# A change to a kernel

A Trainium2 kernel in raw Bass. Each change is traced through the code before it is run; then its result is given, and at the end why.

## The inputs

The reference program's inputs, by name, type and shape:

~~~text
x: float32 [100000, 32]
src: int32 [25000]
dst: int32 [25000]
edge_attr_10: float32 [25000, 10]
edge_attr_3: float32 [25000, 3]
edge_weight: float32 [25000]
L0_gnn_W1: float32 [10, 16]
L0_gnn_W2: float32 [16, 896]
L1_gnn_Wq: float32 [4, 32, 32]
L1_gnn_Wk: float32 [4, 32, 32]
L1_gnn_Wv: float32 [4, 32, 32]
L1_gnn_Wout: float32 [32, 32]
~~~

## The kernel

This version passes the check below. Parts that the changes do not touch are left out, as marked.

~~~python
import numpy as np
import concourse.bass as bass
from concourse import mybir
from contextlib import ExitStack
F32 = mybir.dt.float32
I32 = mybir.dt.int32
BF16 = mybir.dt.bfloat16
F16 = mybir.dt.float16
ALU = mybir.AluOpType
ACT = mybir.ActivationFunctionType
AX = mybir.AxisListType.X
P = 128
FEAT = 32
EMB = 10
HID = 16
MOUT = 8
HEADS = 4
EPS = 1e-5
TANH_GAIN = 1.593
PW_S = 0.17677669529663687
PW_V = 0.25
BIG = float(1 << 20)
FAR = 1.0e30
def build_gnn(nc, x, src, dst, attr10, attr3, weight, W1, W2, Wq, Wk, Wv, Wout, out):
    N = x.shape[0]
    E = src.shape[0]
    GA = 7
    T = -(-E // P)
    T = -(-T // (4 * GA)) * (4 * GA)
    TAIL = E - (P - 1) * T
    NG = T // GA
    SC = 4 * MOUT
    VU = 2 * MOUT
    OG = 3 * MOUT
    OUTS = 2 * OG
    ROW = FEAT + MOUT
    NR = 2 * GA
    SLOTS = 6
    UNITS = 5
    KU = SLOTS * VU
    TACT = 3
    NDV = GA - 1
    CH = 7
    NCH = UNITS * GA // CH
    RPP = N // P
    DR = -(-RPP // NG)
    ND = NG
    DLAST = RPP - (ND - 1) * DR
    DREM = N - P * RPP
    assert 0 < TAIL <= T and T % GA == 0 and 0 < DLAST < DR and DREM <= P and HEADS == 4
    assert N <= 4 * 25600 and UNITS * GA == CH * NCH
    HALF = T // 2
    CT = 14
    NCHUNK = T // CT
    PAIRS = CT // 2
    BTILES = 2 * CT
    NB = T // BTILES
    assert NB * BTILES == T and HALF <= P and 2 * T <= 512
    NONE_ROW = P * T
    rs = nc.dram_tensor("run_sums", [P * T + 1, FEAT], F32, kind="Internal").ap()
    src_cols = nc.dram_tensor("src_by_columns", [T, P], F32, kind="Internal").ap()
    ROUNDS1 = [n for n in range(1, NG) if n % 2 == 0][:12]
    D1 = len(ROUNDS1)
    slice_of_round = {n: d for d, n in enumerate(ROUNDS1)}
    GROUPS2 = [g for g in range(3, NG) if g % 3 != 2][:ND - D1]
    assert len(GROUPS2) == ND - D1
    slice_of_group = {g: D1 + i for i, g in enumerate(GROUPS2)}
    ctx = ExitStack()
    with ctx:
        def sb(name, shape, dt=F32):
            return ctx.enter_context(nc.sbuf_tensor(name, shape, dt))
        def pb(name, cols=512):
            return ctx.enter_context(nc.psum_tensor(name, [P, cols], F32))
        def sem(name):
            return ctx.enter_context(nc.semaphore(name))
        def part(area, at, *dims, parts=P):
            n = int(np.prod(dims))
            v = area[0:parts, at:at + n]
            names = "abcd"[:len(dims)]
            return v.rearrange(f"p ({' '.join(names)}) -> p {' '.join(names)}", **dict(zip(names, dims))) \
                if len(dims) > 1 else v
        idx_s = sb("src_index", [P, T], I32)
        idx_d = sb("dst_index", [P, T], I32)
        ridx = sb("sum_row_index", [P, T], I32)
        sidx = sb("scatter_index", [P, T], I32)
        fixidx = sb("fix_index", [P, 1], I32)
        rowidx = sb("first_row_index", [P, 1], I32)
        dstf = sb("dstf", [P, T])
        same = sb("same", [P, T + 1])
        same_far = sb("same_far", [P, T + 1])
        first_run = sb("first_run", [P, T])
        last_run = sb("last_run", [P, T])
        is_last = sb("is_last", [P, T])
        holds = sb("holds", [P, T])
        edge_i = sb("edge_i", [P, 2], I32)
        edge_f = sb("edge_f", [P, 2])
        crossing = sb("crossing", [P, 3, FEAT])
        first_dst = sb("first_dst", [P, 1])
        row_base = sb("row_base", [P, 1], I32)
        row_basef = sb("row_basef", [P, 2])
        xs = sb("x_rows", [P, T, 2, FEAT])
        run = sb("run", [P, T, FEAT])
        agg = sb("agg_or_stacks", [P, T * FEAT])
        h1d_area = sb("h1d_or_products", [P, T * FEAT])
        run_flat = run[:, :, :].rearrange("p t f -> p (t f)")
        aggr = part(agg, 0, T, FEAT)
        h1d = part(h1d_area, 0, T, FEAT)
        at = 0
        stack = part(agg, at, SLOTS * NR * ROW // 2).bitcast(BF16).rearrange("p (n s c) -> p n s c", s=SLOTS, c=VU)
        at += SLOTS * NR * ROW // 2
        stackT = [part(agg, at, UNITS * GA * P // 2, parts=KU).bitcast(BF16).rearrange("c (u e) -> c u e", e=P),
                  sb("stack_turned", [KU, UNITS * GA, P], BF16)]
        at += UNITS * GA * P // 2
        cen = part(agg, at, NR, FEAT)
        at += NR * FEAT
        sqr = part(agg, at, NR, FEAT)
        at += NR * FEAT
        hrow = part(agg, at, GA, UNITS, VU)
        at += NR * ROW
        rest = part(agg, at, UNITS * GA, VU)
        at += NR * ROW
        vprod = part(agg, at, GA, VU, 3)
        at += NR * MOUT * 3
        assert at <= T * FEAT
        hflat = hrow.rearrange("p t u c -> p (t u) c")
# ... lines 126 to 195 left out
        ust = sb("ust", [P, FEAT])
        stat = sb("stat", [P, 4, NR])
        stat_b = sb("stat_b", [P, 2, 4, GA])
        stat_d = sb("stat_d", [P, 4, T])
# ... lines 200 to 225 left out
        src_turned = part(run_flat, at, 2, P, parts=HALF)
        at += 2 * P
        v3 = part(run_flat, at, T, 3)
        at += 3 * T
        length2 = part(run_flat, at, T)
        at += T
        length = part(run_flat, at, T)
        at += T
        wqk = part(run_flat, at, 3, FEAT)
        at += 3 * FEAT
        wqkvT = part(run_flat, at, 3, P, parts=FEAT)
        at += 3 * P
        wout = part(run_flat, at, FEAT, parts=FEAT)
        at += FEAT
        gu = part(run_flat, at, 2, P, parts=FEAT)
        at += 2 * P
        assert at <= T * FEAT
        at = 0
        w2s = part(h1d_area, at, HID, OG, parts=SC)
        at += HID * OG
        w2d = part(h1d_area, at, HID, MOUT, parts=VU)
        at += HID * MOUT
        w2e = part(h1d_area, at, HID, MOUT, parts=VU)
        at += HID * MOUT
        w2v = part(h1d_area, at, HID, MOUT, parts=VU)
        at += HID * MOUT
        w2s_rest = part(h1d_area, at, HID, OG, parts=SC)
        at += HID * OG
        w2v_rest = part(h1d_area, at, HID, MOUT, parts=VU)
        at += HID * MOUT
        w2s_part = part(h1d_area, at, 3 * HID * OG // 2, parts=SC).bitcast(BF16).rearrange(
            "p (a j o) -> p a j o", a=3, o=OG)
        at += 3 * HID * OG // 2
        w2v_part = part(h1d_area, at, 3 * HID * MOUT // 2, parts=VU).bitcast(BF16).rearrange(
            "p (a j o) -> p a j o", a=3, o=MOUT)
        at += 3 * HID * MOUT // 2
        zero_row = part(h1d_area, at, FEAT, parts=1)
        at += FEAT
        assert at <= 2 * GA * HID * OG
        small = pb("small")
        turn = [pb("turnA"), pb("turnB")]
        tens = [pb("tens0", 1024), pb("tens1", 1024)]
        sums = pb("sums")
        outs = sums[:, 0:GA * OUTS].rearrange("p (t o) -> p t o", o=OUTS)
        parts_of = small[:, 384:384 + 2 * BTILES].rearrange("p (b t) -> p b t", b=2)
        s_pad = sem("edge_list_pads_set")
        s_padf = sem("feature_pads_set")
        s_dst = sem("dst_loaded")
        s_src = sem("src_loaded")
        s_prev = sem("dst_before_loaded")
        s_borders = sem("borders_loaded")
        s_feat = sem("edge_features_loaded")
        s_wz = sem("weight_buffers_zeroed")
        s_wl = sem("weights_loaded")
        s_w2p = sem("w2_parts_ready")
        s_w2 = sem("w2_stacks_loaded")
        s_wT = sem("attention_weights_turned")
        s_wTs = sem("turned_weights_on_sbuf")
        s_gps = sem("folded_weights_ready")
        s_gsb = sem("folded_weights_on_sbuf")
        s_gbd = sem("block_weights_loaded")
        s_flags = sem("partition_flags_ready")
        s_id0 = sem("identity_zeroed")
        s_id = sem("identity_ready")
        s_base = sem("row_bases_ready")
        s_vsq = sem("vector_norms_summed")
        s_vstd = sem("vector_norms_ready")
        s_cross = sem("crossing_flags_ready")
        s_crossT = sem("crossing_flags_turned")
        s_idx = sem("dst_index_ready")
        s_srcf = sem("src_as_floats")
        s_srcT = sem("src_turned")
        s_srcS = sem("turned_src_on_sbuf")
        s_srcD = sem("turned_src_in_dram")
        s_zero = sem("zero_row_ready")
        s_zeroD = sem("zero_row_in_dram")
        s_free0 = sem("prologue_buffers_free")
        s_gath = [sem(f"rows_gathered{g}") for g in range(NG)]
        s_cen = sem("centred")
        s_sq = sem("squared")
        s_pos = sem("positive_parts_ready")
        s_var = sem("variance_summed")
        s_std = sem("deviation_ready")
        s_h = sem("normalized_rows_ready")
        s_hi = sem("first_parts_ready")
        s_r1 = sem("first_rests_ready")
        s_mid = sem("second_parts_ready")
        s_lo = sem("stacks_ready")
        s_turn = sem("units_turned")
        s_turned = sem("turned_units_on_sbuf")
        s_tens = sem("tensor_product_ready")
        s_tfree = sem("tensor_product_read_by_vector")
        s_tact = sem("tensor_product_read_by_scalar")
        s_half = sem("first_tiles_halved")
        s_sumA = sem("first_tiles_summed")
        s_sumB = sem("outputs_summed")
        s_vmix = sem("outputs_read_by_vector")
        s_tanh = sem("gates_ready")
        s_same = sem("segment_flags_spread")
        s_run = sem("running_sums_ready")
        s_runc = sem("running_sums_kept")
        s_rs = sem("running_sums_in_dram")
        s_embT = sem("emb_turned")
        s_embS = sem("emb_on_sbuf")
        s_hps = sem("hidden_product_ready")
        s_hid = sem("hidden_ready")
        s_xl = [sem("dense_rows_loaded0"), sem("dense_rows_loaded1")]
        s_dcen = sem("dense_centred")
        s_dsq = sem("dense_squared")
        s_dvar = sem("dense_variance_summed")
        s_dstd = sem("dense_deviation_ready")
        s_ddone = sem("dense_rows_ready")
        s_dout = sem("dense_rows_stored")
        s_firsts = sem("first_run_sums_gathered")
        s_ends = sem("segment_ends_ready")
        s_endT = sem("segment_ends_turned")
        s_carT = sem("carries_scanned")
        s_car = sem("carries_ready")
        s_fix = sem("fix_rows_ready")
        s_fixd = sem("fix_rows_scattered")
        s_back = sem("running_sums_reloaded")
        s_vb = sem("src_spread")
        s_S = sem("steps_ready")
        s_diff = sem("differences_ready")
        s_cnt = sem("counts_ready")
        s_ridx = sem("sum_rows_found")
        s_dc = sem("dst_centred")
        s_dq = sem("dst_squared")
        s_dv = sem("dst_variance_summed")
        s_dd = sem("dst_deviation_ready")
        s_h1d = sem("dst_h_ready")
        s_bc = sem("src_centred")
        s_bq = sem("src_squared")
        s_bv = sem("src_variance_summed")
        s_bd = sem("src_deviation_ready")
        s_hdT = sem("dst_rows_turned")
        s_hdS = sem("turned_dst_rows_on_sbuf")
        s_q = sem("query_ready")
        s_qfree = sem("query_read")
        s_sm = sem("max_subtracted")
        s_e = sem("exponentials_ready")
        s_z = sem("weighted_rows_ready")
        s_zT = sem("weighted_rows_turned")
        s_zS = sem("turned_weighted_rows_on_sbuf")
        s_y = sem("edge_outputs_ready")
        s_yread = sem("edge_outputs_read")
        s_yflag = sem("output_flags_spread")
        s_yfree = sem("output_flags_used")
        s_orow = sem("output_rows_ready")
        s_osc = sem("output_rows_scattered")
        block = ctx.enter_context(nc.Block())
        def pieces_of(n):
            return ((0, 112), (112, n))
        def edge_loads(eng, dest, source, s):
            w = 1 if len(source.shape) == 1 else source.shape[1]
            flat = source if w == 1 else source.rearrange("e c -> (e c)")
            for a, b in pieces_of(P - 1):
                v = flat[a * T * w:b * T * w].rearrange("(p n) -> p n", p=b - a)
                eng.dma_start(dest[a:b, 0:T * w], v).then_inc(s, 16)
            v = flat[(P - 1) * T * w:E * w].rearrange("(p n) -> p n", p=1)
            eng.dma_start(dest[P - 1:P, 0:TAIL * w], v).then_inc(s, 16)
        def cols(ap, g, n=GA):
            return ap[:, g * n:(g + 1) * n]
        def spread(ap, axis, dims):
            full = [slice(None)] * (len(ap.shape) + 1)
            full[axis] = None
            return ap[tuple(full)].to_broadcast(dims)
        def tile_read(t):
            g, r = divmod(t, GA)
            if r == TACT:
                return None, g + 1
            return NDV * g + (r if r < TACT else r - 1) + 1, None
        N_LOADS = 2 * 3 + 2 + GA + 3 + 1
        N_STACKS = 3 * SLOTS
# ... lines 400 to 419 left out
            for place, which in enumerate((0, 0, 1, 1, 2, 0)):
                rows = slice(place * VU, (place + 1) * VU)
                for u in range(2):
                    sp.dma_start(w_s[rows, u, :, :], w2s_part[u * VU:(u + 1) * VU, which]).then_inc(s_w2, 16)
                sp.dma_start(w_v[rows, :, :], w2v_part[:, which]).then_inc(s_w2, 16)
            xrows = x[0:P * RPP, :].rearrange("(p r) f -> p (r f)", p=P)
            orows = out[0:P * RPP, :].rearrange("(p r) f -> p (r f)", p=P)
            def rows_of(d):
                return DLAST if d == ND - 1 else DR
            def load(d):
                n = rows_of(d)
                sp.dma_start(xin[:, d % 2, 0:n, :].rearrange("p r f -> p (r f)"),
                             xrows[:, d * DR * FEAT:(d * DR + n) * FEAT]).then_inc(s_xl[d % 2], 16)
                if d == ND - 1:
                    sp.dma_start(xin[0:DREM, d % 2, DLAST, :], x[P * RPP:N, :]).then_inc(s_xl[d % 2], 16)
            def store(d):
                n = rows_of(d)
                sp.wait_ge(s_ddone, d + 1)
                sp.dma_start(orows[:, d * DR * FEAT:(d * DR + n) * FEAT],
                             xin[:, d % 2, 0:n, :].rearrange("p r f -> p (r f)")).then_inc(s_dout, 16)
                if d == ND - 1:
                    sp.dma_start(out[P * RPP:N, :], xin[0:DREM, d % 2, DLAST, :]).then_inc(s_dout, 16)
            def reload(d):
                if d < ND:
                    sp.wait_ge(s_dout, 16 * (d - 1))
                    load(d)
            load(0)
            load(1)
            sp.wait_ge(s_zero, 1)
            sp.dma_start(rs[NONE_ROW:NONE_ROW + 1, :], zero_row).then_inc(s_zeroD, 16)
            sp.wait_ge(s_srcS, 1)
            for a in range(2):
                sp.dma_start(src_cols[a * HALF:(a + 1) * HALF, :], src_turned[:, a, :]).then_inc(s_srcD, 16)
            sp.wait_ge(s_srcD, 32)
            def spread_src(c):
                sp.dma_start(vb[:, :], src_cols[c * CT:(c + 1) * CT, :].rearrange("(o t) e -> o (t e)", o=1)
                             .to_broadcast([P, CT * P])).then_inc(s_vb, 16)
            spread_src(0)
            for g in range(NG):
                if g in slice_of_round:
                    d = slice_of_round[g]
                    store(d)
                    reload(d + 2)
                sp.wait_ge(s_runc, g + 1)
                sp.dma_start(cols(rs_rows, g), cols(run, g)).then_inc(s_rs, 16)
            chunk = 1
            for c in range(1, 5):
                sp.wait_ge(s_S, c)
                sp.wait_ge(s_diff, PAIRS * c)
                spread_src(c)
                if c == 1:
                    sp.wait_ge(s_fixd, 16)
                    sp.dma_start(run[:, :, :], rs_rows).then_inc(s_back, 16)
                chunk = c + 1
            for g in range(NG):
                if g in slice_of_group:
                    d = slice_of_group[g]
                    store(d)
                    reload(d + 2)
                if g % 2 == 1 and chunk < NCHUNK:
                    sp.wait_ge(s_S, chunk)
                    sp.wait_ge(s_diff, PAIRS * chunk)
                    spread_src(chunk)
                    chunk += 1
            assert chunk == NCHUNK
            sp.wait_ge(s_dout, 16 * (ND + 1))
        @block.gpsimd
        def _(pool):
            nc.gpsimd.memset(ident[:], 0.0).then_inc(s_id0, 1)
            nc.gpsimd.iota(row_base[:], [[0, 1]], base=0, channel_multiplier=T).then_inc(s_base, 1)
            pool.wait_ge(s_id0, 1)
            nc.gpsimd.affine_select(out=ident[:], in_=ident[:], compare_op=ALU.not_equal, fill=1.0, base=0,
                                    pattern=[[-1, P]], channel_multiplier=1).then_inc(s_id, 1)
            pool.wait_ge(s_id, 1)
            nc.gpsimd.tensor_copy(identb[:], ident[:]).then_inc(s_id, 1)
            pool.wait_ge(s_src, 16 * 3)
            pool.wait_ge(s_idx, 1)
            for t in range(T):
                for side, idx in enumerate((idx_s, idx_d)):
                    nc.gpsimd.indirect_dma_start(
                        xs[:, t, side, :], None, x, bass.IndirectOffsetOnAxis(ap=idx[:, t:t + 1], axis=0)
                    ).then_inc(s_gath[t // GA], 16)
            pool.wait_ge(s_rs, 16 * NG)
            nc.gpsimd.indirect_dma_start(
                ends[:, 1, :], None, rs, bass.IndirectOffsetOnAxis(ap=rowidx[:, 0:1], axis=0)
            ).then_inc(s_firsts, 16)
            pool.wait_ge(s_fix, 1)
            nc.gpsimd.indirect_dma_start(
                rs, bass.IndirectOffsetOnAxis(ap=rowidx[:, 0:1], axis=0), fixrow[:], None
            ).then_inc(s_fixd, 16)
            pool.wait_ge(s_fixd, 16)
            pool.wait_ge(s_zeroD, 16)
            for t in range(T):
                if t % BTILES == 0:
                    pool.wait_ge(s_ridx, t // BTILES + 1)
                nc.gpsimd.indirect_dma_start(
                    aggr[:, t, :], None, rs, bass.IndirectOffsetOnAxis(ap=ridx[:, t:t + 1], axis=0)
                ).then_inc(s_gath[t // GA], 16)
            pool.wait_ge(s_dout, 16 * (ND + 1))
            for t in range(T):
                if t % GA == 0:
                    pool.wait_ge(s_orow, t // GA + 1)
                nc.gpsimd.indirect_dma_start(
                    out, bass.IndirectOffsetOnAxis(ap=sidx[:, t:t + 1], axis=0), aggr[:, t, :], None,
                    bounds_check=N - 1, oob_is_err=False
                ).then_inc(s_osc, 16)
            pool.wait_ge(s_fix, 2)
            nc.gpsimd.indirect_dma_start(
                out, bass.IndirectOffsetOnAxis(ap=fixidx[:, 0:1], axis=0), fixrow[:], None,
                bounds_check=N - 1, oob_is_err=False
            ).then_inc(s_osc, 16)
            pool.wait_ge(s_osc, 16 * (T + 1))
        @block.scalar
        def _(act):
            act.wait_ge(s_wz, 1)
            loads = []
            def load(dest, source):
                act.dma_start(dest, source).then_inc(s_wl, 16)
                loads.append(1)
            w2_rows = W2.rearrange("j (i u w) -> i u j w", i=7, w=MOUT)
            WA_S, WB_S, WA_G, WB_G, WC, WD, WE = range(7)
            load(w2d, w2_rows[WD])
            load(w2e, w2_rows[WE])
            for rows, plan in ((slice(0, VU), (WA_S, WA_G, WC)), (slice(VU, SC), (WB_S, WB_G, WE))):
                for col, which in enumerate(plan):
                    load(w2s[rows, :, col * MOUT:(col + 1) * MOUT], w2_rows[which])
            for t in range(GA):
                load(w1bd[t * EMB:(t + 1) * EMB, t * HID:(t + 1) * HID], W1)
            for a, w in enumerate((Wq, Wk, Wv)):
                load(wqk[:, a, :], w.rearrange("h f o -> (h f) o"))
            load(wout, Wout)
            assert len(loads) == N_LOADS
            act.wait_ge(s_vsq, 1)
            nc.scalar.activation(length, length2, ACT.Sqrt).then_inc(s_vstd, 1)
            act.wait_ge(s_srcT, 1)
            nc.scalar.copy(src_turned, turn[1][0:HALF, 0:2 * P].rearrange("p (a e) -> p a e", a=2)).then_inc(s_srcS, 1)
            act.wait_ge(s_wT, 1)
            nc.scalar.copy(wqkvT, turn[0][0:FEAT, 0:3 * P].rearrange("p (a e) -> p a e", a=3)).then_inc(s_wTs, 1)
            act.wait_ge(s_gps, 1)
            nc.scalar.activation(gu[:, 0, :], sums[0:FEAT, 0:P], ACT.Copy, scale=float(FEAT) ** -0.5)
            nc.scalar.activation(gu[:, 1, :], sums[0:FEAT, P:2 * P], ACT.Copy,
                                 scale=1.0 / HEADS).then_inc(s_gsb, 1)
            act.wait_ge(s_gsb, 1)
            for t in range(4):
                rows = slice(t * FEAT, (t + 1) * FEAT)
                act.dma_start(gbd[rows, t, :], gu[:, 0, :]).then_inc(s_gbd, 16)
                act.dma_start(ust[rows, :], gu[:, 1, rows]).then_inc(s_gbd, 16)
            def square(n):
                act.wait_ge(s_cen, n + 1)
                nc.scalar.activation(sqr, cen, ACT.Square).then_inc(s_sq, 1)
                nc.scalar.activation(cen, cen, ACT.Relu).then_inc(s_pos, 1)
            def deviation(n):
                act.wait_ge(s_var, n + 1)
                nc.scalar.activation(stat[:, 2, :], stat[:, 1, :], ACT.Sqrt, bias=eps[:, 0:1],
                                     scale=1.0 / FEAT).then_inc(s_std, 1)
            def dense_square(d):
                act.wait_ge(s_dcen, d + 1)
                nc.scalar.activation(dsqr[:], dcen[:], ACT.Square).then_inc(s_dsq, 1)
            def dense_deviation(d):
                act.wait_ge(s_dvar, d + 1)
                nc.scalar.activation(dstat[:, 2, :], dstat[:, 1, :], ACT.Sqrt, bias=eps[:, 0:1],
                                     scale=1.0 / FEAT).then_inc(s_dstd, 1)
            def take_emb(n):
                act.wait_ge(s_embT, n + 1)
                nc.scalar.copy(embT[:], small[0:GA * EMB, 0:P]).then_inc(s_embS, 1)
            def hidden(n):
                act.wait_ge(s_hps, n + 1)
                if n > 1:
                    act.wait_ge(s_tfree, NDV * (n - 1))
                nc.scalar.activation(hid[:, n % 2].rearrange("p t j -> p (t j)"), small[:, P:P + GA * HID], ACT.Relu,
                                     scale=2.0 ** 0.5 / (4 * EMB ** 0.5)).then_inc(s_hid, 1)
            def first_parts(n):
                act.wait_ge(s_h, n + 1)
                nc.scalar.copy(stack[:, :, 0:SLOTS:2, :], spread(hflat, 2, [P, UNITS * GA, 3, VU])).then_inc(s_hi, 1)
            def second_parts(n):
                act.wait_ge(s_r1, n + 1)
                nc.scalar.copy(stack[:, :, 1:4:2, :], spread(rest, 2, [P, UNITS * GA, 2, VU])).then_inc(s_mid, 1)
            def turned(n, chunks):
                for c in chunks:
                    q = n * NCH + c
                    act.wait_ge(s_turn, q + 1)
                    nc.scalar.copy(stackT[n % 2][:, c * CH:(c + 1) * CH, :].rearrange("c u e -> c (u e)"),
                                   turn[q % 2][0:KU, :].bitcast(BF16)[:, 0:CH * P]).then_inc(s_turned, 1)
            def multiply(g):
                m = g * GA + TACT
                act.wait_ge(s_tens, m + 1)
                if g > 0:
                    act.wait_ge(s_sumB, g)
                bank = tens[m % 2][:, :].rearrange("p (a c) -> p a c", a=2)
                for j in range(HID):
                    last = nc.scalar.activation(prod[:, 2 * TACT:2 * TACT + 2, j, :], bank[:, :, j * OG:(j + 1) * OG],
                                                ACT.Copy, scale=hid[:, g % 2, TACT, j:j + 1])
                last.then_inc(s_tact, 1)
            def flags(g):
                if g > 1:
                    act.wait_ge(s_run, g - 1)
                nc.scalar.copy(sameT[:, g % 2, :, 1:], cols(same, g)[:, None, :].to_broadcast([P, FEAT, GA])
                               ).then_inc(s_same, 1)
            def gates(g):
                act.wait_ge(s_vmix, g + 1)
                nc.scalar.activation(gate[:, 0], outs[:, :, 0:VU], ACT.Tanh).then_inc(s_tanh, 1)
            def keep_run(g):
                act.wait_ge(s_run, g + 1)
                nc.scalar.copy(cols(run, g), runT[:, g % 2, :, 1:].rearrange("p f t -> p t f")).then_inc(s_runc, 1)
# ... lines 624 to 687 left out
            def dst_square(half):
                act.wait_ge(s_dc, half + 1)
                nc.scalar.activation(cols(run, half, T // 2), cols(h1d, half, T // 2), ACT.Square).then_inc(s_dq, 1)
            def dst_deviation(half):
                act.wait_ge(s_dv, half + 1)
                nc.scalar.activation(cols(stat_d[:, 2, :], half, T // 2), cols(stat_d[:, 1, :], half, T // 2),
                                     ACT.Sqrt, bias=eps[:, 0:1], scale=1.0 / FEAT).then_inc(s_dd, 1)
# ... lines 695 to 697 left out
            def src_square(g):
                act.wait_ge(s_bc, g + 1)
                nc.scalar.activation(q1s[:, g % 2], c1s[:, g % 2], ACT.Square).then_inc(s_bq, 1)
            def src_deviation(g):
                act.wait_ge(s_bv, g + 1)
                nc.scalar.activation(stat_b[:, g % 2, 2, :], stat_b[:, g % 2, 1, :], ACT.Sqrt, bias=eps[:, 0:1],
                                     scale=1.0 / FEAT).then_inc(s_bd, 1)
            def take_turned(g):
                act.wait_ge(s_hdT, g + 1)
                if g > 1:
                    act.wait_ge(s_q, g - 1)
                nc.scalar.copy(rowsT[:, g % 2, 0, :], turn[0][:, 0:P])
                nc.scalar.copy(rowsT[0:3 * FEAT, g % 2, 1, :], turn[0][0:3 * FEAT, P:2 * P]).then_inc(s_hdS, 1)
# ... lines 711 to 728 left out
            def take_weighted(g):
                act.wait_ge(s_zT, g + 1)
                if g > 1:
                    act.wait_ge(s_y, g - 1)
                nc.scalar.copy(zT[:, g % 2, 0:4, :].rearrange("c t e -> c (t e)"), tens[g % 2][:, 0:4 * P])
                nc.scalar.copy(zT[:, g % 2, 4:GA, :].rearrange("c t e -> c (t e)"), tens[g % 2][:, 4 * P:GA * P]
                               ).then_inc(s_zS, 1)
            def output_flags(g):
                act.wait_ge(s_yfree, g + 1)
                nc.scalar.copy(yflagT[:, g % 2, :, 1:], cols(same, g)[:, None, :].to_broadcast([P, FEAT, GA])
                               ).then_inc(s_yflag, 1)
# ... lines 740 to 769 left out
            def turn_emb(n):
                if n > 0:
                    pe.wait_ge(s_embS, n)
                nc.tensor.transpose(small[0:GA * EMB, 0:P], cols(emb, n).rearrange("p t c -> p (t c)"), ident[:]
                                    ).then_inc(s_embT, 1)
            def hidden_product(n):
                pe.wait_ge(s_embS, n + 1)
                if n > 0:
                    pe.wait_ge(s_hid, n)
                nc.tensor.matmul(small[:, P:P + GA * HID], embT[:], w1bd[:], start=True, stop=True).then_inc(s_hps, 1)
# ... lines 780 to 808 left out
            def sum_tiles(a, b, first, end, terms):
                for j in range(first, end):
                    mm = nc.tensor.matmul(sums[:, a * OUTS:b * OUTS].rearrange("p (c o) -> p c o", o=OG), ident[:],
                                          prod[:, 2 * a:2 * b, j, :], start=(j == 0), stop=(j == terms - 1))
                return mm
            def sum_first(g):
                pe.wait_ge(s_half, g + 1)
                if g > 0:
                    pe.wait_ge(s_tanh, g)
                    pe.wait_ge(s_vmix, g)
                sum_tiles(0, TACT, 0, HID // 2, HID // 2).then_inc(s_sumA, 1)
            def sum_rest(g, half):
                if half == 0:
                    pe.wait_ge(s_tfree, NDV * (g + 1))
                    pe.wait_ge(s_tact, g + 1)
                mm = sum_tiles(TACT, GA, half * HID // 2, (half + 1) * HID // 2, HID)
                if half == 1:
                    mm.then_inc(s_sumB, 1)
# ... lines 827 to 871 left out
            def cross(n, done):
                pe.wait_ge(s_ends, done + 1)
                if done == 0:
                    pe.wait_ge(s_firsts, 16)
                nc.tensor.transpose(small[0:n, 0:P], ends[:, 0, 0:n], ident[:])
                nc.tensor.transpose(small[0:n, P:2 * P], ends[:, 1, 0:n], ident[:]).then_inc(s_endT, 1)
                pe.wait_ge(s_carT, done + 1)
                nc.tensor.transpose(small[:, 2 * P:2 * P + n], carryT[0:n, 0, :], ident[0:n, 0:n])
                nc.tensor.transpose(small[:, 2 * P + FEAT:2 * P + FEAT + n], carryT[0:n, 1, :],
                                    ident[0:n, 0:n]).then_inc(s_car, 1)
# ... lines 882 to 887 left out
            def turn_rows(g):
                if g == 0:
                    pe.wait_ge(s_h1d, 1)
                if g == NG // 2:
                    pe.wait_ge(s_h1d, 2)
                if g > 0:
                    pe.wait_ge(s_hdS, g)
                rows = cols(h1d, g).rearrange("p t f -> p (t f)")
                nc.tensor.transpose(turn[0][:, 0:P], rows[:, 0:P], ident[:])
                nc.tensor.transpose(turn[0][0:3 * FEAT, P:2 * P], rows[:, P:], ident[:]).then_inc(s_hdT, 1)
            def query(g):
                pe.wait_ge(s_hdS, g + 1)
                if g > 1:
                    pe.wait_ge(s_qfree, g - 1)
                nc.tensor.matmul(tens[g % 2][:, 0:4 * P], rowsT[:, g % 2, 0, :],
                                 gbd[:, :, :].rearrange("p t e -> p (t e)"), start=True, stop=True)
                nc.tensor.matmul(tens[g % 2][:, 4 * P:GA * P], rowsT[0:3 * FEAT, g % 2, 1, :],
                                 gbd[0:3 * FEAT, 0:3, :].rearrange("p t e -> p (t e)"),
                                 start=True, stop=True).then_inc(s_q, 1)
# ... lines 907 to 918 left out
            def turn_weighted(g):
                pe.wait_ge(s_z, g + 1)
                if g > 1:
                    pe.wait_ge(s_zS, g - 1)
                else:
                    pe.wait_ge(s_qfree, NG)
                for t in range(GA):
                    mm = nc.tensor.transpose(tens[g % 2][:, t * P:(t + 1) * P], zbuf[:, g % 2, t, :], ident[:])
                mm.then_inc(s_zT, 1)
            def outputs(g):
                pe.wait_ge(s_zS, g + 1)
                if g > 1:
                    pe.wait_ge(s_yread, g - 1)
                for t in range(GA):
                    mm = nc.tensor.matmul(turn[g % 2][:, t * FEAT:(t + 1) * FEAT], zT[:, g % 2, t, :], ust[:],
                                          start=True, stop=True)
                mm.then_inc(s_y, 1)
# ... lines 936 to 942 left out
        def _(dve):
# ... lines 944 to 964 left out
            v.memset(keepT[:], 0.0)
            v.memset(endT[:], 0.0)
            v.memset(runT, 0.0)
            v.memset(sameT[:], 0.0)
            v.memset(wscale[0:SC], 1.5 ** 0.5 * PW_V)
            v.drain()
            v.memset(wscale[0:VU], PW_V)
            dve.wait_ge(s_src, 16 * 3)
            v.tensor_copy(srcf, idx_s[:])
            v.drain().then_inc(s_srcf, 1)
            v.tensor_scalar(bias_q[:], srcf, -64.0, -6.0, ALU.mult, ALU.add)
            dve.wait_ge(s_feat, 16 * 9)
            v.tensor_tensor(v3, unit, unit, ALU.mult)
            v.tensor_scalar(wn, wn, TANH_GAIN, None, ALU.mult)
            v.drain()
            v.tensor_reduce(length2, v3, AX, ALU.add).then_inc(s_vsq, 1)
            v.tensor_tensor(same[:, 1:T], dstf[:, 1:T], dstf[:, 0:T - 1], ALU.is_equal)
            v.tensor_scalar(first_run[:], dstf[:], dstf[:, 0:1], None, ALU.is_equal)
            v.tensor_scalar(last_run[:], dstf[:], dstf[:, T - 1:T], None, ALU.is_equal)
            dve.wait_ge(s_borders, 16 * 3)
            v.tensor_copy(edge_f[:], edge_i[:])
            v.drain()
            v.tensor_copy(holds[:, 0:T - 1], same[:, 1:T])
            v.memset(holds[:, T - 1:T], 1.0)
            v.tensor_scalar(is_last[:], same[:, 1:T + 1], -1.0, 1.0, ALU.mult, ALU.add)
            v.tensor_tensor(crossing[:, 0, 0:1], edge_f[:, 0:1], dstf[:, 0:1], ALU.is_equal)
            v.tensor_tensor(crossing[:, 1, 0:1], dstf[:, T - 1:T], edge_f[:, 1:2], ALU.is_equal)
            v.drain()
            v.tensor_copy(crossing[:, 2, :], first_run[:, T - 1:T].to_broadcast([P, FEAT]))
            v.tensor_copy(crossing[:, 0, 1:FEAT], crossing[:, 0, 0:1].to_broadcast([P, FEAT - 1]))
            v.tensor_copy(crossing[:, 1, 1:FEAT], crossing[:, 1, 0:1].to_broadcast([P, FEAT - 1])).then_inc(s_cross, 1)
            goes_on = same_far
            v.tensor_copy(goes_on[:, 0:T - 1], same[:, 1:T])
            v.drain()
            v.tensor_copy(goes_on[:, T - 1:T], crossing[:, 1, 0:1])
            v.drain()
            v.tensor_tensor(goes_on[:, 0:T], goes_on[:, 0:T], first_run[:], ALU.max)
            v.tensor_tensor(fixrow[:, 0:1], crossing[:, 1, 0:1], crossing[:, 2, 0:1], ALU.mult)
            v.drain()
            v.scalar_tensor_tensor(sidx[:], goes_on[:, 0:T], BIG, dstf[:], ALU.mult, ALU.add)
            v.scalar_tensor_tensor(fixidx[:], fixrow[:, 0:1], BIG, dstf[:, 0:1], ALU.mult, ALU.add)
            dve.wait_ge(s_base, 1)
            v.tensor_copy(row_basef[:, 0:1], row_base[:])
            v.tensor_reduce(row_basef[:, 1:2], first_run[:], AX, ALU.add)
            v.drain()
            v.scalar_tensor_tensor(rowidx[:], row_basef[:, 0:1], -1.0, row_basef[:, 1:2], ALU.add, ALU.add)
            dve.wait_ge(s_crossT, 1)
            v.tensor_copy(flagT[:], small[0:FEAT, 0:3 * P].rearrange("p (a e) -> p a e", a=3))
            v.drain()
            v.tensor_tensor(keepT[:, 0, 1:P], flagT[:, 0, 1:P], flagT[:, 2, 0:P - 1], ALU.mult)
            v.tensor_tensor(keepT[:, 1, 0:P - 1], flagT[:, 1, 0:P - 1], flagT[:, 2, 1:P], ALU.mult)
            v.drain()
            for a in range(2):
                v.tensor_scalar(farT[:, a, :], flagT[:, a, :], FAR, -FAR, ALU.mult, ALU.add)
                v.tensor_scalar(farT[:, 2 + a, :], keepT[:, a, :], FAR, -FAR, ALU.mult, ALU.add)
            v.drain().then_inc(s_flags, 1)
            dve.wait_ge(s_vstd, 1)
            v.reciprocal(length2, length)
            v.drain()
            v.tensor_tensor(unit, unit, spread(length2, 2, [P, T, 3]), ALU.mult)
            dve.wait_ge(s_wl, 16 * N_LOADS)
            v.tensor_scalar(w2s[:, :, 0:2 * MOUT], w2s[:, :, 0:2 * MOUT], PW_S, None, ALU.mult)
            v.tensor_scalar(w2s[:, :, 2 * MOUT:], w2s[:, :, 2 * MOUT:], wscale[0:SC, 0:1], None, ALU.mult)
            v.tensor_scalar(w2d, w2d, PW_V * 3.0 ** -0.5, None, ALU.mult)
            v.drain()
            v.scalar_tensor_tensor(w2v, w2e, -PW_V * 6.0 ** -0.5, w2d, ALU.mult, ALU.add)
            v.drain()
            for which in range(3):
                for whole, left, parts in ((w2s, w2s_rest, w2s_part), (w2v, w2v_rest, w2v_part)):
                    v.tensor_copy(parts[:, which], whole if which == 0 else left)
                v.drain()
                for whole, left, parts in ((w2s, w2s_rest, w2s_part), (w2v, w2v_rest, w2v_part)):
                    if which < 2:
                        v.tensor_tensor(left, whole if which == 0 else left, parts[:, which], ALU.subtract)
                v.drain()
            v.drain().then_inc(s_w2p, 1)
            def row_sums(n):
                dve.wait_ge(s_gath[n], 16 * NR)
                v.tensor_reduce(stat[:, 0, :], cols(xs, n).rearrange("p t s f -> p (t s) f"), AX, ALU.add)
            def centre(n):
                v.scalar_tensor_tensor(cen, cols(xs, n).rearrange("p t s f -> p (t s) f"), float(FEAT),
                                       spread(stat[:, 0, :], 2, [P, NR, FEAT]), ALU.mult, ALU.subtract
                                       ).then_inc(s_cen, 1)
            def variance(n):
                dve.wait_ge(s_sq, n + 1)
                v.tensor_reduce(stat[:, 1, :], sqr, AX, ALU.add).then_inc(s_var, 1)
            def normalize(n):
                dve.wait_ge(s_std, n + 1)
                v.reciprocal(stat[:, 3, :], stat[:, 2, :])
                v.drain()
                dve.wait_ge(s_pos, n + 1)
                ends_of = cen.rearrange("p (t s) f -> p t s f", s=2)
                scale_of = stat[:, 3, :].rearrange("p (t s) -> p t s", s=2)
                v.tensor_tensor(hrow[:, :, 0, :].rearrange("p t (s u) -> p t s u", s=2), ends_of[:, :, :, 0:MOUT],
                                spread(scale_of, 3, [P, GA, 2, MOUT]), ALU.mult)
                for s in range(2):
                    v.tensor_tensor(hrow[:, :, 1:4, s * MOUT:(s + 1) * MOUT].rearrange("p t k u -> p t u k"),
                                    ends_of[:, :, s, MOUT:].rearrange("p t (u k) -> p t u k", k=3),
                                    scale_of[:, :, s][:, :, None, None].to_broadcast([P, GA, MOUT, 3]), ALU.mult)
                v.drain()
                v.tensor_tensor(vprod, hrow[:, :, 1:4, :].rearrange("p t k c -> p t c k"),
                                spread(cols(unit, n), 2, [P, GA, VU, 3]), ALU.mult)
                v.drain()
                v.tensor_reduce(hrow[:, :, 4, :], vprod, AX, ALU.add).then_inc(s_h, 1)
            def first_rest(n):
                dve.wait_ge(s_hi, n + 1)
                v.tensor_tensor(rest, hflat, stack[:, :, 0, :], ALU.subtract).then_inc(s_r1, 1)
            def third_part(n):
                dve.wait_ge(s_mid, n + 1)
                v.tensor_tensor(stack[:, :, SLOTS - 1, :], rest, stack[:, :, 1, :], ALU.subtract).then_inc(s_lo, 1)
            def halve(g):
                v.drain()
                v.tensor_tensor(prod[:, 0:2 * TACT, 0:HID // 2, :], prod[:, 0:2 * TACT, 0:HID // 2, :],
                                prod[:, 0:2 * TACT, HID // 2:, :], ALU.add).then_inc(s_half, 1)
            def multiply(g, t):
                m = g * GA + t
                dve.wait_ge(s_tens, m + 1)
                if g > 0 and t == 0:
                    dve.wait_ge(s_sumA, g)
                if t == 0:
                    dve.wait_ge(s_hid, g + 1)
                v.tensor_tensor(
                    prod[:, 2 * t:2 * t + 2],
                    tens[m % 2][:, :].rearrange("p (a c) -> p a c", a=2)[:, :, 0:HID * OG].rearrange(
                        "p a (j o) -> p a j o", o=OG),
                    hid[:, g % 2, t, :][:, None, :, None].to_broadcast([P, 2, HID, OG]), ALU.mult).then_inc(s_tfree, 1)
            def dense_sums(d):
                turns = d // 2 + 1 + (1 if d == ND - 1 else 0)
                dve.wait_ge(s_xl[d % 2], 16 * turns)
                v.tensor_reduce(dstat[:, 0, :], xin[:, d % 2], AX, ALU.add)
            def dense_centre(d):
                v.scalar_tensor_tensor(dcen[:], xin[:, d % 2], float(FEAT), spread(dstat[:, 0, :], 2, [P, DR, FEAT]),
                                       ALU.mult, ALU.subtract).then_inc(s_dcen, 1)
            def dense_variance(d):
                dve.wait_ge(s_dsq, d + 1)
                v.tensor_reduce(dstat[:, 1, :], dsqr[:], AX, ALU.add).then_inc(s_dvar, 1)
            def dense_scale(d):
                dve.wait_ge(s_dstd, d + 1)
                v.reciprocal(dstat[:, 3, :], dstat[:, 2, :])
                v.drain()
                v.scalar_tensor_tensor(dcen[:], dcen[:], 0.0, spread(dstat[:, 3, :], 2, [P, DR, FEAT]),
                                       ALU.max, ALU.mult)
            def dense_add(d):
                v.drain()
                v.tensor_tensor(xin[:, d % 2], xin[:, d % 2], dcen[:], ALU.add).then_inc(s_ddone, 1)
            row_sums(0)
            v.drain()
            centre(0)
            dve.wait_ge(s_prev, 32)
            v.tensor_scalar(dpart, dstf[:], float(N), None, ALU.min)
            v.tensor_copy(dstep, dprev_i)
            v.tensor_copy(first_dst[:], dstf[:, 0:1])
            v.drain()
            v.memset(first_dst[0:1, :], -1.0)
            v.tensor_tensor(dstep, dpart, dstep, ALU.subtract)
# ... lines 1120 to 1145 left out
            def outputs(g):
                dve.wait_ge(s_sumB, g + 1)
                v.tensor_tensor(vmix[:], spread(outs[:, :, VU:OG], 3, [P, GA, MOUT, 3]),
                                spread(cols(unit, g), 2, [P, GA, MOUT, 3]), ALU.mult)
                v.tensor_copy(msgT[:, :, 0:1], runT[:, 1 - g % 2, :, GA:])
                v.drain()
                v.tensor_tensor(vmix[:], vmix[:], outs[:, :, OG:].rearrange("p t (k w) -> p t w k", k=3), ALU.add
                                ).then_inc(s_vmix, 1)
# ... lines 1154 to 1211 left out
            def search_steps(c):
                dve.wait_ge(s_vb, 16 * (c + 1))
                if c > 0:
                    dve.wait_ge(s_diff, PAIRS * c)
                v.tensor_scalar(steps[:], vb[:], first_dst[:, 0:1], None, ALU.is_ge).then_inc(s_S, 1)
            def decode(b):
                dve.wait_ge(s_cnt, 2 * PAIRS * (b + 1))
                above, parts = cols(greater, b, BTILES), parts_of[:, b % 2]
                v.tensor_copy(found_i[:], above)
                v.drain()
                v.tensor_copy(found_f[:, 0], found_i[:])
                v.drain()
                v.tensor_tensor(found_f[:, 1], above, found_f[:, 0], ALU.subtract)
                v.scalar_tensor_tensor(found_f[:, 0], parts, float(T), found_f[:, 0], ALU.mult, ALU.subtract)
                v.drain()
                v.tensor_scalar(found_f[:, 1], found_f[:, 1], 0.00124, None, ALU.is_gt)
                v.drain()
                v.scalar_tensor_tensor(found_f[:, 0], found_f[:, 0], float(-1 - NONE_ROW), found_f[:, 1], ALU.add, ALU.mult)
                v.drain()
                v.tensor_scalar(cols(ridx, b, BTILES), found_f[:, 0], float(NONE_ROW), None, ALU.add).then_inc(s_ridx, 1)
            def cross(n, done, far):
                v.drain().then_inc(s_ends, 1)
                dve.wait_ge(s_endT, done + 1)
                if far:
                    v.memset(endT[0:n, 0, 0:1], -FAR)
                    v.memset(endT[0:n, 1, P - 1:P], -FAR)
                f0, f1 = (farT[0:n, 0], farT[0:n, 1]) if far else (flagT[0:n, 0], flagT[0:n, 1])
                k0, k1 = (farT[0:n, 2], farT[0:n, 3]) if far else (keepT[0:n, 0], keepT[0:n, 1])
                op = ALU.add if far else ALU.mult
                v.tensor_tensor(endT[0:n, 0, 1:P], f0[:, 1:P], small[0:n, 0:P - 1], op)
                v.tensor_tensor(endT[0:n, 1, 0:P - 1], f1[:, 0:P - 1], small[0:n, P + 1:2 * P], op)
                v.drain()
                init = -FAR if far else 0.0
                op1 = ALU.max if far else ALU.add
                v.tensor_tensor_scan(carryT[0:n, 0, :], k0, endT[0:n, 0, :], init, op, op1)
                v.tensor_tensor_scan(carryT[0:n, 1, ::-1], k1[:, ::-1], endT[0:n, 1, ::-1], init, op, op1)
                v.drain().then_inc(s_carT, 1)
                dve.wait_ge(s_car, done + 1)
                v.tensor_copy(carry[:, :, 0:n], small[:, 2 * P:2 * P + 2 * FEAT].rearrange(
                    "p (a n) -> p a n", a=2)[:, :, 0:n])
                if far:
                    v.memset(endT[0:n, 0, 0:1], 0.0)
                    v.memset(endT[0:n, 1, P - 1:P], 0.0)
                v.drain()
            search_steps(0)
            v.drain()
            v.tensor_copy(ends[:, 0, :], runT[:, (NG - 1) % 2, :, GA])
            cross(FEAT, 0, False)
            v.tensor_tensor(fixrow[:], ends[:, 1, :], carry[:, 0, :], ALU.add).then_inc(s_fix, 1)
            search_steps(1)
            v.tensor_scalar(same_far[:], same[:], FAR, -FAR, ALU.mult, ALU.add)
            decode(0)
            search_steps(2)
            search_steps(3)
            dve.wait_ge(s_back, 16)
            v.tensor_tensor(run[:, :, :], run[:, :, :], spread(is_last[:], 2, [P, T, FEAT]), ALU.mult)
            v.drain()
            for f in range(FEAT):
                v.tensor_tensor_scan(run[:, ::-1, f], holds[:, ::-1], run[:, ::-1, f], carry[:, 1, f:f + 1],
                                     ALU.mult, ALU.add)
            decode(1)
            x1d = xs[:, :, 1, :]
            H = T // 2
            for half in range(2):
                v.tensor_tensor(cols(x1d, half, H), cols(x1d, half, H), cols(run, half, H), ALU.add)
            v.drain()
            for half in range(2):
                v.tensor_reduce(cols(stat_d[:, 0, :], half, H), cols(x1d, half, H), AX, ALU.add)
                v.drain()
                v.scalar_tensor_tensor(cols(h1d, half, H), cols(x1d, half, H), float(FEAT),
                                       spread(cols(stat_d[:, 0, :], half, H), 2, [P, H, FEAT]),
                                       ALU.mult, ALU.subtract).then_inc(s_dc, 1)
            for half in range(2):
                dve.wait_ge(s_dq, half + 1)
                v.tensor_reduce(cols(stat_d[:, 1, :], half, H), cols(run, half, H), AX, ALU.add).then_inc(s_dv, 1)
            def dst_h(half):
                dve.wait_ge(s_dd, half + 1)
                v.reciprocal(cols(stat_d[:, 3, :], half, H), cols(stat_d[:, 2, :], half, H))
                v.drain()
                v.scalar_tensor_tensor(cols(h1d, half, H), cols(h1d, half, H), 0.0,
                                       spread(cols(stat_d[:, 3, :], half, H), 2, [P, H, FEAT]), ALU.max, ALU.mult
                                       ).then_inc(s_h1d, 1)
            dst_h(0)
            def source_rows(g):
                dve.wait_ge(s_gath[g], 16 * (NR + GA))
                b = g % 2
                v.tensor_tensor(cols(aggr, g), cols(aggr, g), cols(xs, g)[:, :, 0, :], ALU.add)
                v.drain()
                v.tensor_reduce(stat_b[:, b, 0, :], cols(aggr, g), AX, ALU.add)
                v.drain()
                v.scalar_tensor_tensor(c1s[:, b], cols(aggr, g), float(FEAT),
                                       spread(stat_b[:, b, 0, :], 2, [P, GA, FEAT]), ALU.mult,
                                       ALU.subtract).then_inc(s_bc, 1)
            chunk = 4
            source_rows(0)
            dst_h(1)
            for g in range(NG):
                b = g % 2
                d = slice_of_group.get(g)
                if d is not None:
                    dense_sums(d)
                    v.drain()
                    dense_centre(d)
                dve.wait_ge(s_bq, g + 1)
                v.tensor_reduce(stat_b[:, b, 1, :], q1s[:, b], AX, ALU.add).then_inc(s_bv, 1)
                if d is not None:
                    dense_variance(d)
                if g + 1 < NG:
                    source_rows(g + 1)
                dve.wait_ge(s_bd, g + 1)
                v.reciprocal(stat_b[:, b, 3, :], stat_b[:, b, 2, :])
                v.drain()
                v.scalar_tensor_tensor(cols(aggr, g), c1s[:, b], 0.0, spread(stat_b[:, b, 3, :], 2, [P, GA, FEAT]),
                                       ALU.max, ALU.mult)
                if d is not None:
                    dense_scale(d)
                v.drain()
                dve.wait_ge(s_q, g + 1)
                v.tensor_tensor(hprod, tens[b][:, 0:GA * P].rearrange("p (t h f) -> p t h f", t=GA, h=HEADS),
                                spread(cols(aggr, g), 2, [P, GA, HEADS, FEAT]), ALU.mult).then_inc(s_qfree, 1)
                if d is not None:
                    dense_add(d)
                v.drain()
                v.tensor_reduce(cols(score.rearrange("p h t -> p t h"), g), hprod, AX, ALU.add)
                if g % 2 == 1 and chunk < NCHUNK:
                    search_steps(chunk)
                    if chunk % 2 == 1:
                        decode(chunk // 2)
                    chunk += 1
            assert chunk == NCHUNK
            v.drain()
            v.tensor_scalar(first_far, first_run[:], FAR, -FAR, ALU.mult, ALU.add)
            v.tensor_scalar(last_far, last_run[:], FAR, -FAR, ALU.mult, ALU.add)
            for h in range(HEADS):
                v.tensor_tensor_scan(seg_f[:, h, :], same_far[:, 0:T], score[:, h, :], -FAR, ALU.add, ALU.max)
                v.tensor_tensor_scan(seg_b[:, h, ::-1], same_far[:, T:0:-1], score[:, h, ::-1], -FAR, ALU.add,
                                     ALU.max)
            v.drain()
            v.tensor_copy(ends[:, 0, 0:HEADS], seg_f[:, :, T - 1])
            v.tensor_copy(ends[:, 1, 0:HEADS], seg_b[:, :, 0])
            v.tensor_tensor(seg_m, seg_f, seg_b, ALU.max)
            cross(HEADS, 1, True)
            for a, far_at in ((0, first_far), (1, last_far)):
                for h in range(HEADS):
                    v.scalar_tensor_tensor(seg_m[:, h, :], far_at, carry[:, a, h:h + 1], seg_m[:, h, :], ALU.add, ALU.max)
                v.drain()
            v.tensor_tensor(seg_b, score, seg_m, ALU.subtract).then_inc(s_sm, 1)
            v.memset(yrunT, 0.0)
            v.memset(yflagT[:], 0.0)
            v.memset(yfirst, 0.0)
            v.drain().then_inc(s_yfree, 2)
            dve.wait_ge(s_e, 1)
            v.memset(seg_b[:, :, T - 1:T], 0.0)
            for h in range(HEADS):
                v.tensor_tensor_scan(seg_f[:, h, :], same[:, 0:T], seg_m[:, h, :], 0.0, ALU.mult, ALU.add)
                v.tensor_tensor_scan(seg_b[:, h, T - 2::-1], seg_m[:, h, T - 1:0:-1], same[:, T - 1:0:-1], 0.0,
                                     ALU.add, ALU.mult)
            v.drain()
            v.tensor_copy(ends[:, 0, 0:HEADS], seg_f[:, :, T - 1])
            v.tensor_tensor(ends[:, 1, 0:HEADS], seg_b[:, :, 0], seg_m[:, :, 0], ALU.add)
            v.drain()
            v.tensor_tensor(seg_b, seg_b, seg_f, ALU.add)
# ... lines 1374 to 1420 left out
_INS = ['x', 'src', 'dst', 'edge_attr_10', 'edge_attr_3', 'edge_weight', 'L0_gnn_W1', 'L0_gnn_W2',
        'L1_gnn_Wq', 'L1_gnn_Wk', 'L1_gnn_Wv', 'L1_gnn_Wout']
def kernel(**inputs):
# ... lines 1424 to 1429 left out
    for name in _INS:
        a = _np.ascontiguousarray(inputs[name])
        arrays[f"in_{name}"] = a
        args.append(nc.dram_tensor(f"in_{name}", a.shape, _mybir.dt.from_np(a.dtype), kind="ExternalInput").ap())
    shape = arrays["in_x"].shape
    args.append(nc.dram_tensor("out_dram", shape, _mybir.dt.float32, kind="ExternalOutput").ap())
# ... lines 1436 to 1438 left out
~~~

## The check

Each version is built for the chip and then run in the instruction-level simulator with its race detector on. The run must end, and the outputs must be finite and agree with the reference within bounds. A version can fail by a data race, a semaphore race, a deadlock, NaN or inf, wrong values, a read of memory that it has not written, or a refusal by the build. The simulator fills memory that was never written with NaN and refuses most reads of bytes that still belong to an earlier tile.

## Change 1, to the kernel above

~~~diff
--- before.py
+++ after.py
@@ -35,6 +35,7 @@
     OUTS = 2 * OG
     ROW = FEAT + MOUT
     NR = 2 * GA
+    AHEAD = 4
     SLOTS = 6
     UNITS = 5
     KU = SLOTS * VU
@@ -494,8 +495,13 @@
             nc.gpsimd.tensor_copy(identb[:], ident[:]).then_inc(s_id, 1)
             pool.wait_ge(s_src, 16 * 3)
             pool.wait_ge(s_idx, 1)
+            def in_flight(call):
+                if call >= AHEAD:
+                    g, n = divmod(call - AHEAD, NR)
+                    pool.wait_ge(s_gath[g], 16 * (n + 1))
             for t in range(T):
                 for side, idx in enumerate((idx_s, idx_d)):
+                    in_flight(2 * t + side)
                     nc.gpsimd.indirect_dma_start(
                         xs[:, t, side, :], None, x, bass.IndirectOffsetOnAxis(ap=idx[:, t:t + 1], axis=0)
                     ).then_inc(s_gath[t // GA], 16)
~~~

### Trace

1. The diff has three hunks.
 - Hunk 1 adds the Python constant `AHEAD = 4`. It allocates no buffer, bank or semaphore.
 - Hunk 2 adds the helper `in_flight(call)` in the gpsimd block: `pool.wait_ge(s_gath[g], 16 * (n + 1))` with `g, n = divmod(call - AHEAD, NR)`.
 - Hunk 3 calls `in_flight(2 * t + side)` ahead of each row gather into `xs[:, t, side, :]`. The gathers, their indices and their increments are unchanged.

2. Indices. `NR = 2 * GA = 14`, and the calls are numbered `2 * t + side`. The gather of call k increments `s_gath[t // GA]`, and `t // 7` equals `k // 14`. So `divmod(call - 4, 14)` names the semaphore of call-4 and its place in the group.
 - Calls 0 to 3: no wait.
 - Call 4: `s_gath[0] >= 16`. Call 5: `>= 32`.
 - Call 17: call 13 gives g = 0, n = 13, so `s_gath[0] >= 224`.
 - Call 18: `s_gath[1] >= 16`.
 - Last call, 2T-1: call 2T-5 gives g = NG-1, n = 9, so `s_gath[NG-1] >= 160`.
 The index stays inside the list and no wait names a gather not yet issued.

3. Could the new waits hang? Every awaited value is at most the sum of increments already issued by the same queue: before call 4, gathers 0 to 3 give 64 against the 16 needed; before call 18, group 1 has calls 14 to 17, again 64. The gathers depend on `s_src` and `s_idx`, both awaited earlier. SP and the vector engine need the gathers, but no gather waits on them beyond that. No cycle forms.

4. Are the later users of `s_gath` disturbed? `row_sums(n)` waits `16 * NR = 224`, all 14 row gathers of the group. The second use adds `GA` gathers of `aggr`, awaited as `16 * (NR + GA) = 336`. Those issue only after `pool.wait_ge(s_rs, 16 * NG)`, which follows running sums that consume the rows. The counter values are untouched, and the data reads remain behind full totals.

5. Which increments can satisfy the new wait? Before call 4, gathers 0, 1, 2 and 3 are all outstanding, each adding 16 to `s_gath[0]`. The wait asks for 16 of a possible 64. If gather 1 finishes first, the wait passes with gather 0 unfinished. Partial increments from several gathers can also add up to 16.

6. Does issue from one queue fix that order? The Trainium skill's page on DMA bandwidth and descriptors says a DMA runs on up to 16 engines that finish independently, that nothing orders DMAs across those engines, and that two DMAs in flight sharing one semaphore can let a wait for `16·(k+1)` pass early. It asks for one semaphore per in-flight slot. The new code has exactly the warned shape, with four slots on one semaphore.

7. A middle trip: before call 10 the wait is g = 0, n = 6, value 112. Calls 0 to 9 are issued, up to 160. The earlier wait at call 9 asked for 96, which does not show that calls 0 to 5 in particular are complete. The 112 can come from different subsets. Call 17 is the exception: `s_gath[0]` has all 14 issued and 224 is its full total. Calls 4 to 16, and the same places in every other group, are partial.

8. Do the other printed DMA waits have this shape? `reload(d + 2)` waits `16 * (d + 1)` on `s_dout` when exactly d+1 stores have been issued. `s_xl` has one semaphore per `xin` buffer, and a reuse follows the store of the earlier contents. `s_vb` loads are issued one at a time behind `s_S` and `s_diff`. `s_rs`, `s_osc` and `s_wl` are awaited at full totals. So the partial count is new with this diff.

9. Does the early passing harm data? Each gather writes a distinct `xs[:, t, side, :]`, and consumers wait for 224. Premature passing only lets more gathers be outstanding, as before the change. No data race, wrong value or NaN follows. The fault is in the semaphore alone.

10. Forecast: space, operands, progress and output values appear untouched. What stands is the wait on `s_gath[g]` at a partial count with four same-semaphore gathers outstanding, already present at call 4 on every schedule. A detector that checks which increments meet a wait should report a semaphore race there first. The remaining doubt is whether it treats gathers of one queue as completing in order.

Verdict before the run: it fails with a semaphore race (chance of passing: 21 in 100).

### Result

The version failed with a semaphore race.

~~~text
SemaphoreRace: Pool (I-336) waits for semaphore $132 rows_gathered0 >= 16, which can be met by Pool (I-324) (incremented it to 16) and also by Pool (I-333) (incremented it to 64): on hardware the wait may pass after either.
~~~

## Trying a fix

Step 5 found this: Pool's wait on `rows_gathered0` for 16 is the one before call 4; I-324 (to 16) and I-333 (to 64) are likely gathers 0 and 3. A repair must await exactly everything issued on a semaphore; draining in batches of `AHEAD` leaves the consumers' totals alone.

~~~diff
--- before.py
+++ after.py
@@ -497,6 +497,6 @@
             pool.wait_ge(s_idx, 1)
             def in_flight(call):
-                if call >= AHEAD:
-                    g, n = divmod(call - AHEAD, NR)
+                if call > 0 and call % NR % AHEAD == 0:
+                    g, n = divmod(call - 1, NR)
                     pool.wait_ge(s_gath[g], 16 * (n + 1))
             for t in range(T):
~~~

Before places 4, 8 and 12 of a group the wait asks for 64, 128 and 192, all that was issued on that semaphore; at a group's start it asks for the previous group's 224. Later increments are issued after the wait, and at most four gathers are outstanding. Each target is reachable without another engine, so no deadlock is expected. The risk left is a second fault in unprinted lines that the first one hid. Chance of passing: 94 in 100.

The patched version passed the check.

The pass bears out that drained batches cure the fault; the patched version was not run on a chip. The batches add more order than a window of `AHEAD` needs: the sliding overlap is given up, since each batch finishes before the next starts. "must await exactly everything issued" is too strong: an increment left uncounted is also safe when ordered after the wait or after the counted ones. No other printed wait needs mending.

## Why change 1 failed

The message shows one wait that two different increments can meet. For DMAs in flight, a wait for at least a count is safe only if each increment it leaves uncounted is ordered after the wait or after the increments it counts. The Trainium skill's page on DMA bandwidth and descriptors gives the case met here: DMAs in flight together on one semaphore can fill each other's count. Before the change the printed waits on `s_gath` were at full totals, and the `aggr` gathers were issued only behind `s_rs`, so after the first total had been awaited.

On a chip the throttle could pass early, but each gather writes its own `xs` slice and `row_sums` still waited for all 14. No data would be harmed by the printed lines (not run).

The trace in hindsight. The forecast was right, and by the real cause. Step 5 decided it, and step 6 supplied the rule.

Step 1 is false in "The diff has three hunks": the diff has two, the helper and its call being in one. Step 7 overreaches in "the same places in every other group": in the last group the waits stop at n = 9, as step 2 had worked out, so the places n = 10 to 12 do not occur there.

The result settles the doubt in step 10: the checker does not take gathers of one queue as completing in order. Step 9, that data stays safe, was not run by itself, but the full wait in `row_sums` supports it. The patched version keeps that wait as it was and passed.

To carry over. When a throttle on DMAs in flight is added, check that each wait asks for the full count of everything issued so far on its semaphore, or that each increment it leaves uncounted is ordered after the wait or after the counted ones. Otherwise the count does not identify which DMA finished.
